# A change to a kernel

A Trainium2 kernel in raw Bass. Each change is traced through the code before it is run; then its result is given, and at the end why.

## The inputs

From the reference program:

~~~python
kernel_name = 'mk_gnn_preln_d4_gnn_r16_1c521f'
~~~

The reference program's inputs, by name, type and shape:

~~~text
x: float32 [3125, 256]
src: int32 [103125]
dst: int32 [103125]
edge_attr_18: float32 [103125, 18]
edge_attr_64: float32 [103125, 64]
edge_type_8: int32 [103125]
edge_weight: float32 [103125]
L0_gnn_Wqkv: float32 [256, 512]
L0_gnn_bqkv: float32 [512]
L0_gnn_Wk_rpe: float32 [18, 128]
L0_gnn_bk_rpe: float32 [128]
L0_gnn_Wq_rpe: float32 [18, 128]
L0_gnn_bq_rpe: float32 [128]
L1_gnn_Wq: float32 [256, 256]
L1_gnn_bq: float32 [256]
L1_gnn_Wk: float32 [256, 256]
L1_gnn_bk: float32 [256]
L1_gnn_Wv: float32 [256, 256]
L1_gnn_bv: float32 [256]
L1_gnn_We: float32 [64, 32]
L1_gnn_be: float32 [32]
L1_gnn_Wo: float32 [256, 256]
L1_gnn_bo: float32 [256]
L1_gnn_ln1_g: float32 [256]
L1_gnn_ln1_b: float32 [256]
L1_gnn_ln2_g: float32 [256]
L1_gnn_ln2_b: float32 [256]
L1_gnn_W1: float32 [256, 1024]
L1_gnn_b1: float32 [1024]
L1_gnn_W2: float32 [1024, 256]
L1_gnn_b2: float32 [256]
L1_gnn_alpha: float32 [1]
L1_gnn_beta: float32 [1]
L2_gnn_weight: float32 [8, 256, 256]
L2_gnn_gamma: float32 [256]
L2_gnn_beta: float32 [256]
L3_gnn_W: float32 [256, 256]
L3_gnn_attn_l: float32 [4, 64]
L3_gnn_attn_r: float32 [4, 64]
L3_gnn_bias: float32 [256]
~~~

## The kernel

This version passes the check below. Parts that the changes do not touch are left out, as marked.

~~~python
from contextlib import ExitStack, contextmanager
import concourse.bass as bass
from concourse import mybir
F32 = mybir.dt.float32
BF16 = mybir.dt.bfloat16
I32 = mybir.dt.int32
ALU = mybir.AluOpType
ACT = mybir.ActivationFunctionType
AX_X = mybir.AxisListType.X
P = 128
N, DIM, E = 3125, 256, 103125
BN = P - 2
# ... lines 13 to 15 left out
G = 8
# ... lines 17 to 20 left out
T = 856
STEPS = T // G
PAIRS = G // 2
BUFS, BUFS2 = 4, 6
# ... lines 25 to 34 left out
GROUP = 5
# ... lines 36 to 45 left out
        self.kind, self.heads, self.order = kind, heads, order
        self.q_width, self.koff = q_width, koff
# ... lines 48 to 118 left out
def sort_all(nc, C, A, x, by_src, by_dst, projected, kv0, q0):
    ps = C.psum
# ... lines 121 to 125 left out
    H = projected.shape[1]
# ... lines 127 to 131 left out
    def at(j, b):
        return lambda k, o: j * (ROUND * k) + (b * k + o)
# ... lines 134 to 150 left out
    with phase(nc, "sort") as ph:
# ... lines 152 to 174 left out
        behind = ph.sbuf("behind", [NB, T // 2])
# ... lines 176 to 181 left out
        earlier = ph.sbuf("earlier", [P, 2, P], BF16)
# ... lines 183 to 281 left out
        def lay_out(dve, O, counts, done):
# ... lines 283 to 294 left out
            dve.tensor_scalar(behind[:], duo_f[:], end_row[:], None, ALU.is_ge).then_inc(starts_ready, 1)
# ... lines 296 to 302 left out
        def lay_out_sums(pe, done):
# ... lines 304 to 306 left out
            pe.transpose(ps[:, 2, 0:NB], hist[:], C.ident[0:NB, 0:NB]).then_inc(sums, 1)
            pe.matmul(ps[0:1, 3, 0:T // 2], C.ones[0:NB, 0:1], behind[:], start=True, stop=True).then_inc(sums, 1)
        with ph.block() as block:
# ... lines 310 to 406 left out
            def _(act):
                def stage(j, b):
# ... lines 409 to 411 left out
                    act.copy(feat_out[:, u], ps[:, 2 + u, 0:HALF * 2 * H].rearrange("p (c w) -> p c w", c=G)).then_inc(feat_staged, 1)
                def take(j, b):
                    act.wait_ge(feat_turned, at(j, b)(1, 1))
                    act.copy(feat_t[:, b % 2], ps[:, 4 + b % 2, :].rearrange("p (i e) -> p i e", i=HALF)).then_inc(feat_taken, 1)
# ... lines 416 to 428 left out
        def scatter(K, attr_dram, words, beside):
# ... lines 430 to 449 left out
            with ph.block() as block:
# ... lines 451 to 468 left out
                def _(pool):
                    pool.wait_ge(O.blanked, 16)
                    def body(j, b, ahead, tail):
                        pool.wait_ge(words_ready, at(j, b)(1, 1))
                        pool.wait_ge(attrs_in[b // 2], j * 16 + (32 if tail else 16))
                        for d in range(PAIRS):
                            pool.wait_ge(pos_ready, at(j, b)(PAIRS, d + 1))
# ... lines 476 to 483 left out
                def _(act):
                    act.copy(table[0:NB, 0, :], starts[:]).then_inc(table_ready, 1)
                    beside.scalar_start(act)
                    def keys(j, b):
# ... lines 488 to 490 left out
                        act.copy(halves[:, u, :, 1], K.lo_b[:, cols]).then_inc(seg_ready, 1)
                    def turn(j, b, h):
                        act.wait_ge(turned, at(j, b)(2, h + 1))
                        act.copy(hot_hi_t[0:NB, b % 2, 4 * h:4 * h + 4, :], ps[0:NB, 0, :].rearrange("k (c e) -> k c e", c=4)
                                 ).then_inc(turned_copied, 1)
                    def record_words(j, b):
# ... lines 497 to 499 left out
                        for w, src, whole in words:
                            last = act.copy((reci if whole else rec)[:, b, :, O.words[w]], src[:, cols])
# ... lines 502 to 506 left out
                    def body(j, b, ahead, tail):
                        n = at(j, b)
                        for d in range(PAIRS):
                            act.wait_ge(table_moved, n(PAIRS, d + 1))
                            act.wait_ge(looked_up, n(G, 2 * d))
                            act.copy(table[0:NB, (d + 1) % 2, :], ps[0:NB, TABLE, 0:P]).then_inc(table_ready, 1)
                            if ahead and d == 0:
                                if not opening(j, b, 1):
                                    act.wait_ge(pos_ready, n(PAIRS, 0))
# ... lines 516 to 561 left out
                def _(pe):
                    pe.matmul(ps[:, TABLE, 0:P], C.zeros_b[:], C.zeros_b[:], start=True, stop=False, skip_group_check=True)
                    pe.matmul(ps[0:NB, TABLE, 0:P], C.ident[0:NB, 0:NB], starts[:], start=False, stop=False, skip_group_check=True)
# ... lines 565 to 586 left out
                    def body(j, b, ahead, tail):
                        n, u = at(j, b), b % 2
                        pe.wait_ge(turned_copied, n(2, 2))
                        for d in range(PAIRS):
                            pe.wait_ge(table_ready, n(PAIRS, d + 1))
# ... lines 592 to 609 left out
        class FirstPass:
# ... lines 611 to 638 left out
            def tensor(cls, pe, j, b, d, tail):
                if d == PAIRS - 1 and not opening(j, b, 1):
# ... lines 641 to 683 left out
        class SecondPass:
# ... lines 685 to 731 left out
            def tensor(pe, j, b, d, tail):
                if tail or b != 2:
                    return
                if d == 0:
                    pe.wait_ge(cur_ready, j + 1)
                    pe.wait_ge(qkv_staged, j * 2)
                    for k in range(2):
                        last = pe.transpose(ps[:, SPARE, P * k:P * k + P], cur[:, P * k:P * k + P], C.ident[:])
# ... lines 740 to 752 left out
            def scalar(act, j, b, d, tail):
# ... lines 754 to 762 left out
                if b == 2 and d == 1:
                    act.wait_ge(cur_turned, j + 1)
                    act.copy(cur_t[:], ps[:, SPARE, 0:2 * P].rearrange("p (k e) -> p k e", k=2)).then_inc(cur_copied, 1)
# ... lines 766 to 773 left out
        with ph.block() as block:
            @block.sync
            def _(sp):
                with nc.allow_non_contiguous_dma(reason="one word per tile"):
                    for i, K in enumerate(keys_of):
                        O = K.order
# ... lines 780 to 798 left out
            def _(pe):
                for i, K in enumerate(keys_of):
                    pe.wait_ge(cont_step, 2 * i + 2)
                    for k in range(TB):
                        last = pe.matmul(ps[:, 2 * i + k // 4, P * (k % 4):P * (k % 4) + P],
                                         K.order.cont_key[:, k:k + 1].to_broadcast([P, P]), C.ident[:], start=True, stop=True)
# ... lines 805 to 807 left out
def make_constants(nc, ctx):
    def sb(name, shape, dt=F32):
        return ctx.enter_context(nc.sbuf_tensor(name, shape, dt))
    C = Consts()
    C.psum = ctx.enter_context(nc.psum_tensor("banks", [P, 8, 512], F32))
    C.ident, C.ident_b = sb("ident", [P, P]), sb("ident_b", [P, P], BF16)
    C.lower, C.upper = sb("lower", [P, P]), sb("upper", [P, P])
    C.ones, C.to_next = sb("ones", [P, P]), sb("to_next", [P, P])
    C.zeros_b = sb("zeros_b", [P, P], BF16)
    C.iota, C.iota_i, C.iota_b = sb("iota", [P, P]), sb("iota_i", [P, P], I32), sb("iota_b", [P, P], BF16)
    C.columns, C.minus_p = sb("columns", [P, 2, P]), sb("minus_p", [P, 1])
    C.far_blank = sb("far_blank", [P, DIM + 2 * MOST_HEADS])
    C.far_blanked = nc.alloc_semaphore("far_blanked")
    return C
def make_order(nc, ctx, label, attrs, width, **words):
    def sb(name, shape, dt=F32):
        return ctx.enter_context(nc.sbuf_tensor(f"{label}_{name}", shape, dt))
    O = Order(label, attrs, width, **words)
    O.rec = nc.dram_tensor(f"{label}_records", (EP, width), F32, kind="Internal").ap()
# ... lines 827 to 830 left out
    O.blanked = nc.alloc_semaphore(f"{label}_blanked")
    return O
def blocks_of(eng, O, j, b, bufs):
    word = eng.value_load(O.duo_block[0:1, bass.ds(j * bufs + b, 1)])
    return [((word >> (5 * m)) & 31).with_bounds(min_val=0, max_val=NB - 1) for m in range(PAIRS)]
def edge_layer(nc, C, L, label, tab, q, acc, weights):
    kind, H, O, koff = L.kind, L.heads, L.order, L.koff
    MW, OW, ps = L.msg_width, L.out_width, C.psum
    word0 = 0 if kind < 3 else O.attrs
    RW = O.width - word0
    seg, lo, idx = (O.words[w] - word0 for w in ("seg", "lo", "idx"))
    HG = G * H
    dh = DIM // H
    QW = L.q_width
    DU = PAIRS if kind < 3 else 1
# ... lines 846 to 852 stand in the diff
    HELD = 4
    ROUNDS = -(-STEPS // UNROLL)
    FINAL = STEPS - (ROUNDS - 1) * UNROLL
    def at(j, b):
        return lambda k, o: j * (UNROLL * k) + (b * k + o)
    def size(j):
        return FINAL if isinstance(j, int) and j == ROUNDS - 1 else UNROLL
    def first_steps(j, b, n):
        return isinstance(j, int) and j * UNROLL + b < n
    def before(j, b, lag):
        if b >= lag:
            return j, b - lag
        return None if isinstance(j, int) and j == 0 else (j - 1, UNROLL + b - lag)
    def after(j, b, lead):
        if b + lead < size(j):
            return j, b + lead
        return None if isinstance(j, int) and j == ROUNDS - 1 else (j + 1, b + lead - UNROLL)
    def turn_of(j, b):
        return j * (UNROLL // BUFS) + b // BUFS
# ... lines 872 to 880 left out
    def lagging(j, b, lag):
        if b < size(j):
            return before(j, b, lag)
        return (j, b - lag) if b - lag < FINAL else None
    with phase(nc, label) as ph:
        rec = ph.sbuf("rec", [P, UNROLL, G, RW])
        reci = rec[:].bitcast(I32)
        kv = ph.sbuf("kv", [P, BUFS, G, koff + OW])
        hot = ph.sbuf("hot", [P, 2, G, P])
        hot_t = ph.sbuf("hot_t", [P, 2, G, P], HOT)
# ... lines 891 to 896 left out
        pen = ph.sbuf("pen", [HG, 3, P + 1])
        run_max = ph.sbuf("run_max", [HG, P])
        seg_max = ph.sbuf("seg_max", [HG, P])
        last_max = ph.sbuf("last_max", [HG, P])
        below = ph.sbuf("below", [HG, P])
        expo = ph.sbuf("expo", [HG, P])
        score = ph.sbuf("score", [P, G, H])
        score_raw = ph.sbuf("score_raw", [P, G, H])
        pair_sums = ph.sbuf("pair_sums", [P, HELD, PAIRS, OW])
# ... lines 906 to 909 left out
        if kind == 3:
            q_left = ph.sbuf("q_left", [P, NB, H])
            q_parts = ph.sbuf("q_parts", [P, NB, 3, H], BF16)
            right = ph.sbuf("right", [P, G, H])
# ... lines 914 to 916 left out
        gathered = [[ph.sem(f"gathered{b}{h}") for h in range(2)] for b in range(BUFS)]
# ... lines 918 to 925 left out
        edges_used = ph.sem("edges_used")
        score_done = ph.sem("score_done")
        score_turned = ph.sem("score_turned")
        below_done = ph.sem("below_done")
# ... lines 930 to 939 left out
        sums_copied = ph.sem("sums_copied")
        ends_out = ph.sem("ends_out")
        added = ph.sem("added")
# ... lines 943 to 948 left out
        with ph.block() as block:
            @block.sync
            def _(sp):
# ... lines 952 to 961 left out
                def body(j, b):
# ... lines 963 to 965 left out
                    if not first_steps(j, b, UNROLL):
# ... lines 967 to 971 left out
            def _(pool):
                if kind == 0:
                    pool.memset(w_attr[:], 0.0).then_inc(cleared, 1)
                def body(j, b):
                    r = b % BUFS
                    pool.wait_ge(rec_in[b // LOAD], j * 16 + 16)
                    if not first_steps(j, b, BUFS):
                        pool.wait_ge(summed, at(j, b)(PAIRS, PAIRS) - BUFS * PAIRS)
                    pool.sem_inc(gathers_begun, 1)
                    for c in range(G):
                        pool.indirect_dma_start(kv[:, r, c, 0:koff + DIM], None, tab,
# ... lines 983 to 986 left out
            def _(pe):
# ... lines 988 to 991 left out
                def spread_lo(j, b, h):
# ... lines 993 to 997 left out
                    elif not first_steps(j, b, 1):
# ... lines 999 to 1003 left out
                def front(j, b):
# ... lines 1005 to 1009 left out
                    if not first_steps(j, b, 3):
                        if kind == 0:
                            pe.wait_ge(below_done, n(1, 1) - 3)
                        if kind < 3:
                            pe.wait_ge(tail_copied, n(1, 1) - 3)
                    if kind == 0:
                        for u in range(2):
                            pe.transpose(ps[0:K, 0, P * u:P * u + P],
                                         rec[:, b, 4 * u:4 * u + 4, :].rearrange("p c w -> p (c w)"), C.ident[:])
                    pe.matmul(ps[0:HG, SEG_BANK, 0:P], seg_wide[:].rearrange("p g h -> p (g h)"), C.to_next[:],
                              start=True, stop=True).then_inc(front_turned, 1)
                def expand(j, b, pairs):
                    n = at(j, b)
                    blocks = blocks_of(pe, O, j, b, UNROLL)
                    if kind == 3:
# ... lines 1025 to 1031 stand in the diff
                    for m in pairs:
                        bank = BANKS[(PAIRS * b + m) % 3]
                        out = ps[:, bank, :].rearrange("p (c w) -> p c w", c=2)
                        rows = q[:, bass.ds(blocks[m], 1), :].rearrange("p o w -> p (o w)")
                        if not (isinstance(j, int) and j == 0 and PAIRS * b + m < 3):
                            pe.wait_ge(edges_used, n(PAIRS, m) - 2)
# ... lines 1038 to 1041 left out
                            pe.matmul(ps[:, bank, :], attr_t[:, b % 2, m // 2, :], w_attr[:, u:u + 2, :].rearrange("k c w -> k (c w)"),
                                      start=True, stop=False, skip_group_check=True)
                        for c in range(2):
                            last = pe.matmul(out[:, c, 2 * P - QW:2 * P], hot_t[:, b % 2, 2 * m + c, :], rows, start=(kind == 1),
                                             stop=(kind == 1 or c == 1), skip_group_check=True)
                        last.then_inc(at_edges, 1)
                def turn_scores(j, b):
                    n = at(j, b)
                    pe.wait_ge(score_done, n(1, 1))
                    ahead = after(j, b, 2)
                    if ahead and kind == 0:
                        pe.wait_ge(front_copied, at(*ahead)(1, 1))
                    if not first_steps(j, b, 1):
                        pe.wait_ge(below_done, n(1, 0))
                    pe.sem_inc(turns_begun, 1)
                    pe.transpose(ps[0:HG, 4, P:2 * P], score[:].rearrange("p g h -> p (g h)"), C.ident[:]).then_inc(score_turned, 1)
                def turn_back(j, b):
                    n = at(j, b)
                    pe.wait_ge(exp_done, n(1, 1))
                    pe.wait_ge(max_kept, n(1, 1))
                    ahead = after(j, b, 2)
                    if ahead and kind == 1:
                        pe.wait_ge(front_copied, at(*ahead)(1, 1))
                    if not first_steps(j, b, 1):
                        pe.wait_ge(tail_copied, n(1, 0))
                    pe.sem_inc(turns_begun, 1)
                    pe.transpose(ps[:, 0, 2 * P:2 * P + HG], expo[:], C.ident[0:HG, 0:HG])
                    pe.transpose(ps[:, 0, 2 * P + HG:2 * P + 2 * HG], last_max[:], C.ident[0:HG, 0:HG]).then_inc(exp_turned, 1)
                def sums(j, b, h):
                    n = at(j, b)
                    if h == 0:
# ... lines 1073 to 1082 stand in the diff
                def with_past(j, b, m):
                    n = at(j, b)
                    block = blocks_of(pe, O, j, b, UNROLL)[m]
                    if not (first_steps(j, b, 1) and m == 0):
                        pe.wait_ge(acc_kept, n(PAIRS, m))
                    pe.matmul(ps[:, 6 + m % 2, 0:OW], C.ident[0:BN, :],
# ... lines 1089 to 1094 left out
                def body(j, b):
                    inside = b < size(j)
                    older, oldest = lagging(j, b, 1), lagging(j, b, 2)
                    ahead, beyond = (after(j, b, 1), after(j, b, 2)) if inside else (None, None)
                    if inside:
                        expand(j, b, (2,))
                    if older:
                        turn_scores(*older)
                    if oldest:
                        sums(*oldest, 0)
                        if kind == 1:
                            with_past(*oldest, 0)
                    if inside:
                        expand(j, b, (3,))
                    if oldest and kind == 1:
                        with_past(*oldest, 1)
                    if ahead:
                        spread_lo(*ahead, 1)
                    if older:
                        turn_back(*older)
                    if ahead:
                        expand(*ahead, (0,))
                    if oldest:
                        sums(*oldest, 1)
                        if kind == 1:
                            with_past(*oldest, 2)
# ... lines 1121 to 1124 left out
                    if oldest and kind == 1:
                        with_past(*oldest, 3)
                def body_by_heads(j, b):
                    inside = b < size(j)
                    older, oldest = lagging(j, b, 1), lagging(j, b, 2)
                    ahead, beyond = (after(j, b, 1), after(j, b, 2)) if inside else (None, None)
                    if older:
                        turn_scores(*older)
                    if oldest:
                        sums(*oldest, 0)
# ... lines 1135 to 1138 left out
                    if older:
                        if oldest:
                            pe.wait_ge(msg_done, at(*oldest)(2, 2))
                        turn_back(*older)
                    if oldest:
                        sums(*oldest, 1)
# ... lines 1145 to 1149 left out
            def _(act):
                ends_rows = C.ends[0:T, 0:OW].rearrange("(i q) w -> q i w", q=2)
                def columns(j, b):
                    act.wait_ge(rec_in[b // LOAD], j * 16 + 16)
                    act.copy(lo_b[:], rec[:, b, :, lo])
                    act.copy(seg_wide[:], rec[:, b, :, seg:seg + 1].to_broadcast([P, G, H])).then_inc(cols_ready, 1)
# ... lines 1156 to 1159 left out
                def hot_rows(j, b, h):
                    n = at(j, b)
                    if not first_steps(j, b, 2):
                        act.wait_ge(at_edges, n(DU, 0) - DU)
                    act.wait_ge(lo_apart, n(2, h + 1))
                    act.activation(hot_t[:, b % 2, 4 * h:4 * h + 4, :], apart[:, 4 * h:4 * h + 4, :], ACT.Relu, bias=1.0, scale=-1.0
                                   ).then_inc(hot_t_ready, 1)
                def front(j, b):
                    n = at(j, b)
                    act.wait_ge(front_turned, n(1, 1))
                    if not first_steps(j, b, 3):
                        act.wait_ge(max_kept, n(1, 0) - 2)
                    last = act.mul(pen[:, b % 3, 1:P], ps[0:HG, SEG_BANK, 1:P], BIG)
                    if kind == 0:
                        if not first_steps(j, b, 2):
                            act.wait_ge(at_edges, n(DU, 0) - DU)
                        last = act.copy(attr_t[:, b % 2], ps[0:K, 0, 0:2 * P].rearrange("k (h e) -> k h e", h=2))
                    last.then_inc(front_copied, 1)
                def one_hot(j, b, between=None):
# ... lines 1179 to 1183 left out
                    if between:
                        move_sums(*between, (2,))
                    if not first_steps(j, b, 2):
                        act.wait_ge(summed, n(PAIRS, 0) - PAIRS)
                    act.wait_ge(off_ready, n(1, 1))
                    act.activation(hot[:, b % 2], off[:], ACT.Relu, bias=1.0, scale=-1.0).then_inc(hot_ready, 1)
                def exponentials(j, b):
                    act.wait_ge(below_done, at(j, b)(1, 1))
                    act.activation(expo[:], below[:], ACT.Exp).then_inc(exp_done, 1)
                def tails(j, b):
                    act.wait_ge(exp_turned, at(j, b)(1, 1))
                    act.copy(kv[:, b % BUFS, :, koff + DIM:koff + OW].rearrange("p c (i h) -> p i c h", i=2),
                             ps[:, 0, 2 * P:2 * P + 2 * HG].rearrange("p (i c h) -> p i c h", i=2, c=G)).then_inc(tail_copied, 1)
                def move_sums(j, b, pairs):
                    n = at(j, b)
                    if 0 in pairs and b % HELD == 0:
                        act.wait_ge(ends_out, j * (UNROLL // HELD * 16) + b // HELD * 16)
                    blocks = blocks_of(act, O, j, b, UNROLL) if kind == 1 else None
                    for m in pairs:
                        act.wait_ge(summed, n(PAIRS, m + 1))
                        if kind == 1:
                            act.copy(acc[:, bass.ds(blocks[m], 1), :].rearrange("p o w -> p (o w)"), ps[:, 6 + m % 2, 0:OW]
                                     ).then_inc(acc_kept, 1)
                            act.copy(pair_sums[ENDS:P, b % HELD, m, :], ps[ENDS:P, 6 + m % 2, 0:OW]).then_inc(sums_copied, 1)
# ... lines 1208 to 1214 stand in the diff
                        act.dma_start(ends_rows[:, bass.ds(at(j, b + 1 - held)(PAIRS, 0), held * PAIRS), :],
                                      pair_sums[BN:P, 0:held].rearrange("p s m w -> p (s m) w")).then_inc(ends_out, 16)
                act.wait_ge(dve_set, 2)
                columns(0, 0)
                for h in range(2):
                    part(0, 0, h)
                front(0, 0)
                for h in range(2):
                    hot_rows(0, 0, h)
                columns(0, 1)
                def body(j, b):
                    inside = b < size(j)
                    older, oldest = lagging(j, b, 1), lagging(j, b, 2)
                    ahead, beyond = (after(j, b, 1), after(j, b, 2)) if inside else (None, None)
                    if ahead:
                        part(*ahead, 0)
                        if kind == 3:
                            part(*ahead, 1)
                        front(*ahead)
                        hot_rows(*ahead, 0)
                        if kind == 3:
# ... lines 1236 to 1242 stand in the diff
                        hot_rows(*ahead, 1)
                    if beyond:
                        columns(*beyond)
                    if older and kind < 3:
                        tails(*older)
                    if older:
                        one_hot(*older, oldest if kind == 1 else None)
                    elif oldest and kind == 1:
                        move_sums(*oldest, (2,))
# ... lines 1252 to 1258 stand in the diff
            @block.vector
            def _(dve):
                dve.memset(acc[:], 0.0).then_inc(dve_set, 1)
                dve.memset(pen[:], -BIG).then_inc(dve_set, 1)
                dve.wait_ge(dve_set, 2)
# ... lines 1264 to 1277 left out
                def place(j, b):
                    n = at(j, b)
                    if not first_steps(j, b, 2):
                        dve.wait_ge(off_ready, n(1, 0) - 1)
                    dve.wait_ge(placed, n(2, 1))
                    dve.scalar_tensor_tensor(out=column[:, b % 2, :], in0=tied[:], scalar=float(BN), in1=rec[:, b, :, lo],
                                             op0=ALU.mult, op1=ALU.max).then_inc(placed, 1)
                def scan(j, b, beside):
                    n = at(j, b)
                    behind = pen[:, b % 3]
                    dve.wait_ge(score_turned, n(1, 1))
                    dve.wait_ge(front_copied, n(1, 1))
                    sc_t = ps[0:HG, 4, P:2 * P]
                    dve.tensor_tensor_scan(run_max[:], behind[:, 0:P], sc_t, -BIG, ALU.add, ALU.max).then_inc(scanned, 1)
                    if beside:
                        tie(*beside)
                    dve.wait_ge(scanned, n(2, 1))
                    dve.tensor_tensor_scan(seg_max[:, ::-1], behind[:, 1:P + 1][:, ::-1], run_max[:, ::-1], -BIG,
                                           ALU.add, ALU.max).then_inc(scanned, 1)
                    if beside:
                        place(*beside)
                    dve.wait_ge(scanned, n(2, 2))
                    dve.wait_ge(exp_turned, n(1, 0))
                    dve.tensor_tensor(below[:], sc_t, seg_max[:], ALU.subtract).then_inc(below_done, 1)
                    dve.scalar_tensor_tensor(out=last_max[:], in0=behind[:, 1:P + 1], scalar=0.0, in1=seg_max[:],
                                             op0=ALU.is_lt, op1=ALU.mult).then_inc(max_kept, 1)
                def add_sums(j, b, blocks, m):
                    n = at(j, b)
                    dve.wait_ge(sums_copied, n(PAIRS, m + 1))
                    if not (first_steps(j, b, 1) and m == 0):
                        dve.wait_ge(added, n(PAIRS, m))
                    rows = acc[:, bass.ds(blocks[m], 1), :].rearrange("p o w -> p (o w)")
                    dve.tensor_tensor(rows, pair_sums[:, b % HELD, m, :], rows, ALU.add).then_inc(added, 1)
                def weigh(j, b, h):
                    if h == 0:
                        dve.wait_ge(tail_copied, at(j, b)(1, 1))
                    t, r = slice(4 * h, 4 * h + 4), b % BUFS
                    v4 = kv[:, r, t, koff:koff + DIM].rearrange("p c (h d) -> p c h d", h=H)
                    exps = kv[:, r, t, koff + DIM:koff + MW]
                    if kind == 3:
                        exps = ps[:, 0, 2 * P:2 * P + HG].rearrange("p (c h) -> p c h", h=H)[:, t]
                    dve.tensor_tensor(v4, v4, bc(exps, dh), ALU.mult).then_inc(msg_done, 1)
                def bank_of(b, m):
                    return ps[:, BANKS[(PAIRS * b + m) % 3], :].rearrange("p (c w) -> p c w", c=2)
                def key_half(j, b, h):
# ... lines 1323 to 1329 stand in the diff
                        for m in (2 * h, 2 * h + 1):
                            k2 = kv[:, r, 2 * m:2 * m + 2, 0:QW]
                            dve.wait_ge(at_edges, n(PAIRS, m + 1))
                            dve.tensor_tensor(k2, bank_of(b, m)[:, :, 0:QW], k2, ALU.add).then_inc(keyed, 1)
                    if kind == 1:
                        t = slice(4 * h, 4 * h + 4)
                        k4 = kv[:, r, t, 0:QW].rearrange("p c (h d) -> p c h d", h=H)
                        ep = rec[:, b, t, 0:dh].unsqueeze(2).to_broadcast([P, 4, H, dh])
                        dve.tensor_tensor(k4, k4, ep, ALU.add).then_inc(keyed, 1)
                def multiply_half(j, b, h):
                    n, r = at(j, b), b % BUFS
                    for m in (2 * h, 2 * h + 1):
                        k2 = kv[:, r, 2 * m:2 * m + 2, 0:QW]
                        dve.wait_ge(keyed, n(keyed_links, m + 1 if kind == 0 else h + 1))
                        dve.wait_ge(at_edges, n(PAIRS, m + 1))
                        by = bank_of(b, m)[:, :, QW:2 * QW] if kind == 0 else bank_of(b, m)
                        dve.tensor_tensor(k2, by, k2, ALU.mult).then_inc(edges_used, 1)
                def finish_scores(j, b, between):
                    n, r = at(j, b), b % BUFS
                    if kind == 3:
                        dve.wait_ge(edges_used, n(1, 1))
                        dve.tensor_tensor(score_raw[:], kv[:, r, :, 0:H], right[:], ALU.add).then_inc(keyed, 1)
# ... lines 1352 to 1354 left out
                        dve.wait_ge(score_turned, n(1, 0))
                        dve.scalar_tensor_tensor(out=score[:], in0=score_raw[:], scalar=0.2, in1=score_raw[:],
                                                 op0=ALU.mult, op1=ALU.max).then_inc(score_done, 1)
                        return
                    dve.wait_ge(edges_used, n(PAIRS, PAIRS))
                    products = kv[:, r, :, 0:QW].rearrange("p g (h d) -> p g h d", h=H)
                    if kind == 0:
                        dve.wait_ge(score_turned, n(1, 0))
                        dve.tensor_reduce(score[:], products, AX_X, ALU.add).then_inc(score_done, 1)
# ... lines 1364 to 1366 left out
                    dve.tensor_reduce(score_raw[:], products, AX_X, ALU.add).then_inc(keyed, 1)
# ... lines 1368 to 1370 left out
                    dve.wait_ge(score_turned, n(1, 0))
                    wt = rec[:, b, :, O.words["weight"]:O.words["weight"] + 1].to_broadcast([P, G, H])
                    dve.tensor_tensor(score[:], score_raw[:], wt, ALU.mult).then_inc(score_done, 1)
                def body(j, b):
                    inside = b < size(j)
                    older, oldest, gone = (lagging(j, b, lag) for lag in (1, 2, 3))
                    if kind == 1:
                        gone = None
                    here = (j, b) if inside else None
                    last_add = (lambda: add_sums(*gone, blocks, 3)) if gone else None
                    if inside:
                        key_half(j, b, 0)
                    blocks = blocks_of(dve, O, *gone, UNROLL) if gone else None
                    if gone and kind > 0:
                        add_sums(*gone, blocks, 0)
                    if inside and kind < 3:
                        multiply_half(j, b, 0)
                    if oldest:
                        weigh(*oldest, 0)
                    if gone:
                        add_sums(*gone, blocks, 1 if kind > 0 else 0)
                    if older:
                        scan(*older, here)
# ... lines 1394 to 1396 left out
                    if gone and kind == 0:
                        add_sums(*gone, blocks, 1)
                    if inside:
                        key_half(j, b, 1)
                    if gone and kind > 0:
                        add_sums(*gone, blocks, 2)
                    if inside and kind < 3:
                        multiply_half(j, b, 1)
                    if oldest:
                        weigh(*oldest, 1)
                    if gone and kind == 0:
                        add_sums(*gone, blocks, 2)
                    if inside:
                        finish_scores(j, b, last_add)
                    elif gone:
# ... lines 1412 to 1414 left out
def relation_sums(nc, C, O, label, tab, acc):
# ... lines 1416 to 1418 left out
    ps = C.psum
    BUFS = BUFS2
    UNROLL = 2 * BUFS
    SETS = 3
# ... lines 1423 to 1426 left out
    def at(j, b):
        return lambda k, o: j * (UNROLL * k) + (b * k + o)
    def opening(j, b, n):
        return isinstance(j, int) and j * UNROLL + b < n
    def turn_of(j, b):
        return j * (UNROLL // BUFS) + b // BUFS
# ... lines 1433 to 1438 left out
    def sum_of(b, m):
        return ps[:, 2 * (b % SETS) + m // 2, DIM * (m % 2):DIM * (m % 2) + DIM]
    with phase(nc, label) as ph:
        rec = ph.sbuf("rec", [P, UNROLL, G, RW])
        reci = rec[:].bitcast(I32)
        rows = ph.sbuf("rows", [P, BUFS, G, DIM])
        hot = ph.sbuf("hot", [P, SETS, G, P])
        cleared = ph.sem("cleared")
        rec_in = [ph.sem(f"rec_in{i}") for i in range(UNROLL // LOAD)]
        gathered = [[ph.sem(f"gathered{b}{h}") for h in range(2)] for b in range(BUFS)]
# ... lines 1449 to 1451 left out
        added = ph.sem("added")
        with ph.block() as block:
# ... lines 1454 to 1466 left out
            def _(pool):
                def body(j, b, ahead):
                    r = b % BUFS
                    pool.wait_ge(rec_in[b // LOAD], j * 16 + 16)
                    if not opening(j, b, BUFS):
                        pool.wait_ge(step_summed, at(j, b)(1, 1) - BUFS)
# ... lines 1473 to 1479 left out
            def _(pe):
                def body(j, b, ahead):
                    n = at(j, b)
                    if not opening(j, b, SETS):
                        pe.wait_ge(added, n(PAIRS, 0) - (SETS - 1) * PAIRS)
                    pe.wait_ge(hot_ready, n(1, 1))
                    for m in range(PAIRS):
                        if m % 2 == 0:
                            pe.wait_ge(gathered[b % BUFS][m // 2], turn_of(j, b) * 64 + 64)
                        for c in (2 * m, 2 * m + 1):
                            last = pe.matmul(sum_of(b, m), hot[:, b % SETS, c, :], rows[:, b % BUFS, c, :],
# ... lines 1491 to 1494 left out
            def _(dve):
                dve.tensor_copy(ps[:, IOTA, 0:P], C.iota[:]).then_inc(cleared, 1)
                dve.wait_ge(cleared, 1)
                def one_hot(j, b):
                    if not opening(j, b, SETS):
                        dve.wait_ge(step_summed, at(j, b)(1, 1) - SETS)
                    dve.wait_ge(rec_in[b // LOAD], j * 16 + 16)
                    dve.tensor_tensor(hot[:, b % SETS], ps[:, IOTA, 0:P].unsqueeze(1).to_broadcast([P, G, P]), bc(rec[:, b, :, lo], P),
# ... lines 1503 to 1507 left out
                def body(j, b, ahead):
# ... lines 1509 to 1518 left out
                    for m in range(PAIRS):
                        if not (opening(j, b, 1) and m == 0):
                            dve.wait_ge(added, n(PAIRS, m))
                        part = acc[:, bass.ds(blocks[m], 1), :].rearrange("p o w -> p (o w)")
                        dve.tensor_tensor(part, sum_of(b, m), part, ALU.add).then_inc(added, 1)
                steps(dve, body)
class Parts:
    def __init__(self, ph, L, far_dram):
        H, OW = L.heads, L.out_width
        self.far_dram = far_dram
        self.conts = ph.sbuf("conts", [P, TB, OW])
        self.same = ph.sbuf("same", [P, TRI, P])
        self.sums = ph.sbuf("sums", [P, TB, OW])
# ... lines 1532 to 1536 left out
        self.far = ph.sbuf("far", [P, NB, OW])
# ... lines 1538 to 1563 left out
        H = L.heads
# ... lines 1565 to 1583 left out
def move_parts(act, C, L, S):
    for k in range(TB):
        act.wait_ge(S.conts_summed, k + 1)
        act.copy(S.sums[:, k, 0:L.msg_width], C.psum[:, FAR_BANKS[k % len(FAR_BANKS)], 0:L.msg_width]).then_inc(S.sums_ready, 1)
# ... lines 1588 to 1592 left out
        pool.indirect_dma_start(S.far_dram, bass.IndirectOffsetOnAxis(ap=S.row_i[:, k:k + 1], axis=0), S.sums[:, k, :], None
                                ).then_inc(S.far_out, 16)
# ... lines 1595 to 1619 left out
def group_maxima(dve, L, S, home, g):
    H, MW = L.heads, L.msg_width
# ... lines 1622 to 1627 left out
def group_scales(dve, L, S, home, has_edges, g):
    H, MW = L.heads, L.msg_width
# ... lines 1630 to 1643 left out
def group_join(dve, L, S, home, g, done, extra=0):
    H = L.heads
# ... lines 1646 to 1668 left out
def split_parts(nc, C, L, ph, S, beside=Alone):
    H, O, MW, OW, ps = L.heads, L.order, L.msg_width, L.out_width, C.psum
    dh = DIM // H
    with ph.block() as block:
# ... lines 1673 to 1683 left out
        def _(sp):
            sp.wait_ge(S.cleared, 1)
            sp.dma_start(S.conts[:, 0:TB - 1, 0:OW],
                         C.ends[0:(TB - 1) * P, 0:OW].rearrange("(b p) w -> p b w", p=P)).then_inc(S.conts_in, 16)
            sp.dma_start(S.conts[0:TLAST, TB - 1, 0:OW], C.ends[(TB - 1) * P:T, 0:OW]).then_inc(S.conts_in, 16)
# ... lines 1689 to 1755 left out
        last = dve.bn_aggr(out=M.moments[:, b, :], in_=M.stats[:, b, :])
# ... lines 1757 to 1768 left out
def join_and_project(nc, C, L, label, far_dram, home, x, tables, x_kept, h_kept, ln, weights, key_bias, q_scale, heads):
    ps, O = C.psum, L.order
# ... lines 1771 to 1773 left out
    with phase(nc, label) as ph:
        S = Parts(ph, L, far_dram)
# ... lines 1776 to 1839 left out
        with ph.block() as block:
# ... lines 1841 to 1888 left out
            def _(act):
                def copy_turned(t, i):
# ... lines 1891 to 1896 left out
                    act.copy(hn_t[:, b % 2], ps[:, TURNED + b % 2, 0:2 * P].rearrange("p (k e) -> p k e", k=2)).then_inc(turned_copied, 1)
# ... lines 1898 to 1972 left out
def join_and_forward(nc, C, L, label, far_dram, home, x, rel, x_kept, h_kept, out_w, out_b, alpha_dram, ln, w1, b1, w2, b2, beta_dram, rel_w):
    ps, O = C.psum, L.order
# ... lines 1975 to 1983 left out
    with phase(nc, label) as ph:
        S = Parts(ph, L, far_dram)
# ... lines 1986 to 2043 left out
        with ph.block() as block:
# ... lines 2045 to 2195 left out
            def _(act):
                readers = []
                def copy_turned(multiplied, value):
# ... lines 2199 to 2202 left out
                    act.copy(turned_t[:, t % 3], ps[:, TURNED + t % 2, 0:2 * P].rearrange("p (k e) -> p k e", k=2)).then_inc(turned_copied, 1)
# ... lines 2204 to 2220 left out
                def evacuate(b):
                    for c in range(CHUNKS):
# ... lines 2223 to 2226 left out
                        act.copy(stage[:, n % SLOTS, :], ps[:, CHUNK_BANK[c], :]).then_inc(staged, 1)
# ... lines 2228 to 2301 left out
def batch_norm_and_tables(nc, C, label, agg, x, right, feat, gamma_dram, beta_dram, w_dram, att_l_dram, att_r_dram):
    ps = C.psum
    H = att_l_dram.shape[0]
# ... lines 2305 to 2307 left out
    with phase(nc, label) as ph:
# ... lines 2309 to 2338 left out
        added = ph.sem("added")
# ... lines 2340 to 2352 left out
        with ph.block() as block:
            @block.gpsimd
            def _(pool):
# ... lines 2356 to 2359 left out
                for b in range(NB):
                    pool.wait_ge(staged, b + 1)
                    pool.tensor_copy(right[:, b, :], stage[:, b % 3, H + DIM:WIDE]).then_inc(right_kept, 1)
# ... lines 2363 to 2405 left out
            def _(act):
# ... lines 2407 to 2422 left out
                def copy_turned(b):
# ... lines 2424 to 2426 left out
                    act.copy(h_t[:, b % 2], ps[:, TURNED + b % 2, 0:2 * P].rearrange("p (k e) -> p k e", k=2)).then_inc(turned_copied, 1)
                def evacuate(b):
# ... lines 2429 to 2432 left out
                    act.copy(stage[:, b % 3, :], ps[:, PRODUCT + b % 4, 0:WIDE]).then_inc(staged, 1)
# ... lines 2434 to 2445 left out
            def _(dve):
# ... lines 2447 to 2479 left out
                for s in range(GROUPS + 2):
                    g = s - 1
                    here, there = slice(GROUP * s, GROUP * s + GROUP), slice(GROUP * g, GROUP * g + GROUP)
                    behind = slice(GROUP * (s - 2), GROUP * (s - 1))
                    if s < GROUPS:
                        dve.tensor_tensor(agg[:, here, :], agg[:, here, :], wide(coef[:, 1, :], GROUP), ALU.mult).then_inc(scaled, 1)
                    if 0 <= g < GROUPS:
                        dve.wait_ge(added, g + 1)
# ... lines 2488 to 2490 left out
                    if s < GROUPS:
                        dve.wait_ge(scaled, s + 1)
                        dve.tensor_tensor(x[:, here, :], x[:, here, :], agg[:, here, :], ALU.add).then_inc(added, 1)
# ... lines 2494 to 2498 left out
                    if s >= 2:
                        dve.wait_ge(root_done, s - 1)
                        dve.reciprocal(root[:, 2, behind], root[:, 1, behind]).then_inc(inverse_ready, 1)
# ... lines 2502 to 2508 left out
def combine(nc, C, L, label, far_dram, home, target, bias_dram, out):
    O = L.order
    with phase(nc, label) as ph:
        S = Parts(ph, L, far_dram)
# ... lines 2513 to 2561 left out
def build(nc, A, out):
    with ExitStack() as ctx:
        C = make_constants(nc, ctx)
        by_src = make_order(nc, ctx, "by_src", 18, 24, one=18, seg=19, lo=20, idx=21)
        by_dst = make_order(nc, ctx, "by_dst", 32, 40, seg=32, lo=33, idx=34, rel=35, weight=36)
        C.orders = (by_src, by_dst)
# ... lines 2568 to 2571 left out
        C.ends = table("ends", TB * P, DIM + 2 * MOST_HEADS)
        C.far_tables = [(heads, table(f"far{i}", FAR_ROWS + TB * P, DIM + 2 * heads))
                        for i, heads in enumerate((16, 8, A["L3_gnn_attn_l"].shape[0]))]
# ... lines 2575 to 2578 left out
        with nc.sbuf_tensor("acc0", [P, NB, L.out_width], F32) as acc:
            with nc.sbuf_tensor("q0", [P, NB, P], F32) as q:
# ... lines 2581 to 2589 left out
        with nc.sbuf_tensor("acc1", [P, NB, L.out_width], F32) as acc:
# ... lines 2591 to 2599 left out
        with nc.sbuf_tensor("right3", [P, NB, H3], F32) as right:
            with nc.sbuf_tensor("agg2", [P, NB, DIM], F32) as agg:
# ... lines 2602 to 2604 left out
            with nc.sbuf_tensor("acc3", [P, NB, L.out_width], F32) as acc:
# ... lines 2606 to 2628 left out
~~~

## The check

Each version is built for the chip and then run in the instruction-level simulator with its race detector on. The run must end, and the outputs must be finite and agree with the reference within bounds. A version can fail by a data race, a semaphore race, a deadlock, NaN or inf, wrong values, a read of memory that it has not written, or a refusal by the build. The simulator fills memory that was never written with NaN and refuses most reads of bytes that still belong to an earlier tile.

## Change 1, to the kernel above

~~~diff
--- before.py
+++ after.py
@@ -846,7 +846,8 @@
     HOT = F32 if kind < 3 else BF16
     BANKS = (1, 2, 5)
     LO_BANKS = (3, 3) if kind < 3 else (3, 2)
-    SEG_BANK = {0: 4, 1: 0, 3: 5}[kind]
+    SEG_BANK = {0: 4, 1: 0, 3: 4}[kind]
+    SUM_BANKS = (6, 7) if kind < 3 else (6, 7, 1, 5)
     UNROLL = 12
     LOAD = 4
     ENDS = 96
@@ -1025,7 +1026,7 @@
                         pe.wait_ge(hot_t_ready, n(2, 2))
                         pe.wait_ge(edges_used, n(1, 0))
                         for c in range(G):
-                            last = pe.matmul(ps[:, 1, 3 * H * c:3 * H * c + 3 * H], hot_t[:, b % 2, c, :],
+                            last = pe.matmul(ps[:, 0, 3 * H * c:3 * H * c + 3 * H], hot_t[:, b % 2, c, :],
                                              q_parts[:, bass.ds(blocks[c // 2], 1)].rearrange("p o i h -> p (o i h)"), start=True, stop=True)
                         last.then_inc(at_edges, 1)
                         return
@@ -1073,10 +1074,10 @@
                         pe.wait_ge(hot_ready, n(1, 1))
                     pe.wait_ge(msg_done, n(2, h + 1))
                     for m in (2 * h, 2 * h + 1):
-                        if not (first_steps(j, b, 1) and m < 2):
-                            pe.wait_ge(sums_copied, n(PAIRS, m) - 1)
+                        if not (first_steps(j, b, 1) and m < len(SUM_BANKS)):
+                            pe.wait_ge(sums_copied, n(PAIRS, m) - (len(SUM_BANKS) - 1))
                         for c in (2 * m, 2 * m + 1):
-                            last = pe.matmul(ps[:, 6 + m % 2, 0:OW], hot[:, b % 2, c, :], kv[:, b % BUFS, c, koff:koff + OW],
+                            last = pe.matmul(ps[:, SUM_BANKS[m % len(SUM_BANKS)], 0:OW], hot[:, b % 2, c, :], kv[:, b % BUFS, c, koff:koff + OW],
                                              start=(c % 2 == 0), stop=(kind != 1 and c % 2 == 1))
                         if kind != 1:
                             last.then_inc(summed, 1)
@@ -1208,7 +1209,7 @@
                             continue
                         if not first_steps(j, b, 1):
                             act.wait_ge(added, n(PAIRS, m) - (PAIRS - 1))
-                        act.copy(pair_sums[:, b % HELD, m, :], ps[:, 6 + m % 2, 0:OW]).then_inc(sums_copied, 1)
+                        act.copy(pair_sums[:, b % HELD, m, :], ps[:, SUM_BANKS[m % len(SUM_BANKS)], 0:OW]).then_inc(sums_copied, 1)
                     if PAIRS - 1 in pairs and (b % HELD == HELD - 1 or b == size(j) - 1):
                         held = b % HELD + 1
                         act.wait_ge(sums_copied, n(PAIRS, PAIRS))
@@ -1236,7 +1237,7 @@
                             hot_rows(*ahead, 1)
                     if older:
                         exponentials(*older)
-                    if oldest:
+                    if oldest and kind < 3:
                         move_sums(*oldest, (0, 1))
                     if ahead and kind < 3:
                         part(*ahead, 1)
@@ -1252,7 +1253,7 @@
                     if older and kind == 3:
                         tails(*older)
                     if oldest:
-                        move_sums(*oldest, (3,) if kind == 1 else (2, 3))
+                        move_sums(*oldest, ((2, 3), (3,), None, range(PAIRS))[kind])
                 steps(act, body)
                 drained(body)
                 act.wait_ge(ends_out, -(-STEPS // HELD) * 16)
@@ -1323,7 +1324,7 @@
                     n, r = at(j, b), b % BUFS
                     if kind == 3 and h == 0:
                         dve.wait_ge(at_edges, n(1, 1))
-                        dve.tensor_reduce(right[:], ps[:, 1, 0:3 * HG].rearrange("p (g i h) -> p g h i", g=G, i=3), AX_X, ALU.add
+                        dve.tensor_reduce(right[:], ps[:, 0, 0:3 * HG].rearrange("p (g i h) -> p g h i", g=G, i=3), AX_X, ALU.add
                                           ).then_inc(edges_used, 1)
                     dve.wait_ge(gathered[r][h], turn_of(j, b) * 64 + 64)
                     if kind == 0:
~~~

### Trace

1. The diff, in order.
 - Hunk 1: `SEG_BANK` for kind 3 goes from PSUM bank 5 to bank 4; new tuple `SUM_BANKS`, (6, 7) for kinds 0 and 1, (6, 7, 1, 5) for kind 3.
 - Hunk 2: kind 3's `expand` writes bank 0, columns 0 to 3*HG, instead of bank 1; semaphore `at_edges`.
 - Hunk 3: `sums` takes its bank from `SUM_BANKS` and waits `sums_copied` at a distance of `len(SUM_BANKS) - 1`.
 - Hunk 4: `move_sums` reads that bank.
 - Hunk 5: the early `move_sums(*oldest, (0, 1))` is skipped for kind 3.
 - Hunk 6: the final `move_sums` takes (2, 3), (3,) or `range(PAIRS)` by kind.
 - Hunk 7: the vector engine's `tensor_reduce` into `right` reads bank 0.

2. Kinds 0 and 1 first. `len(SUM_BANKS)` is 2, so `m < 2`, distance 1 and `SUM_BANKS[m % 2]` = 6 + m % 2 are the old values. The tuple indexed by `kind` gives (2, 3) for kind 0 and (3,) for kind 1. Nothing changes there.

3. Kind 3, four sum banks. Pair m uses 6, 7, 1, 5. At step s the wait is `sums_copied >= 4s + m - 3`. Step 0: m < 4, no waits. Step 1, m=0: 1, which is step 0's copy of pair 0 in bank 6. Step 1, m=3: 4, step 0's pair 3 in bank 5. Step 106, m=2: 423, step 105's pair 2 (4*105+3). Each wait names the last reader of that bank. Banks 1 and 5 have no other printed user in kind 3: `expand` left bank 1, the segment matmul left bank 5, and `bank_of` is used only in `key_half` for kind 0 and in `multiply_half` for kinds below 3. This closes.

4. Does moving the copies to the end of ACT's body block anything? At body b ACT copies step b-2 after `tails(b-1)`. PE's `sums(b-2, 1)` follows `turn_back(b-1)`, whose inputs `exp_done` and `max_kept` do not need those copies. The copy of pair m at step s waits `added >= 4s + m - 3`, which is step s-1's pair m, done by DVE in body b through `add_sums(*gone, ...)` and `last_add`. DVE's `add_sums(b-3)` in body b needs copies from ACT's body b-1. PE's next `sums` waits come one body later. No cycle shows. The operands are legal: ACT and DVE read fp32 PSUM, PE writes it.

5. Bank 4 in kind 3. It now holds the segment row at columns 0 to 127 and the turned scores at P to 2P. Writers: PE `front` and PE `turn_scores`. Readers: ACT `act.mul(pen[...], ps[0:HG, SEG_BANK, 1:P], BIG)` and DVE `scan` (`sc_t` in bank 4). The columns are disjoint, but the Trainium skill's PSUM page says a collision is by bank and 32-partition quadrant, disjoint columns included. Both writes start at partition 0 and cover HG partitions, so the quadrants coincide.

6. Which waits keep the sharers apart? Kind 0 had this sharing and carries two guards: in `front`, `if kind == 0: pe.wait_ge(below_done, n(1, 1) - 3)`; in `turn_scores`, `if ahead and kind == 0: pe.wait_ge(front_copied, ...)`. Both exclude kind 3. The calls to `front` in `body_by_heads` are in omitted lines, so each possible place is tested.
 - It must precede `turn_back(older)` of body b for step b+1: ACT does `front(*ahead)` before `exponentials(*older)`, and `turn_back` waits `exp_done`. A later place would hang the passing code.
 - If, for step b+1, it stands between `turn_scores(b-1)` and `turn_back(b-1)`, PE writes bank 4 while DVE may be in `scan(b-1)` reading bank 4; the printed waits of `front` for kind 3 include none on `below_done`.
 - If it stands at the end of the body for `beyond`, take b=5: PE issues `front(7)` at the end of body 5, then `turn_scores(5)` in body 6 after `score_done >= 6`. ACT reads segment row 7 in its body 6, after whatever `tails(4)`, `one_hot(4)` and `move_sums(3)` remain of body 5. `score_done(5)` comes from DVE body 5 and does not depend on that read. PE can write bank 4 while ACT reads it.

7. Could another printed wait close the second case? `expand(6)` waits `hot_t_ready n(2, 2)` = 14, that is hot rows of step 6, which ACT makes in body 5, before its `front(7)`. The `front_copied` wait in DVE's `scan(4)` of body 5 is for step 4. `turn_scores(5)` has `below_done n(1, 0)` = 5, i.e. step 4's scan, which protects the score columns from DVE only. None reaches the copy of step 7.

8. Bank 0 in kind 3. It holds the turned exponentials at 2P onward, written by `turn_back`, read by ACT `tails` and, for kind 3, by DVE `weigh` (`exps = ps[:, 0, 2 * P:2 * P + HG]`). Now `expand` also writes it over all partitions. Its waits are `hot_t_ready n(2, 2)` and `edges_used n(1, 0)`, plus any in lines left out.
 - If `expand(b+1)` comes before `turn_back(b-1)`: `sums(b-2, 0)` has waited only for the first `msg_done`; DVE's `weigh(b-2, 1)` may still read bank 0. `edges_used >= b+1` is met at the very start of DVE's body b, before both `weigh` halves.
 - If it comes after `turn_back(b-1)`: `msg_done` covers DVE, but ACT's `tails(b-1)` waits `exp_turned` from that transpose and reads bank 0 while PE goes on to `expand`. `hot_t_ready` of step b+1 is incremented before `tails(b-1)` in ACT's order, so it does not cover that read.
 In both places a PE write and a reader of bank 0 are unordered on the printed waits.

9. Hunk 7 reads where `expand` writes, under `at_edges n(1, 1)`, so values are right. Yet `turn_back` can write bank 0 while DVE reduces it: its waits `exp_done`, `max_kept`, `tail_copied` and old `msg_done` belong to earlier steps, with none on `edges_used` for an `expand` issued ahead. This is one more exposure of the same sort.

10. Weighing. The four-bank rotation, the counts and the copy order hold; no deadlock or bad value is seen. The new sharing of banks 4 and 0 in kind 3 lacks the ordering that kind 0 carries explicitly, and every possible place of the omitted calls leaves one pair of engines open. The race detector should report a PSUM bank conflict in the kind 3 layer. The remaining doubt is an omitted wait that happens to cover all of them.

Verdict before the run: it fails with a data race (chance of passing: 10 in 100).

### Result

The version failed with a data race.

~~~text
PsumBankConflict: PSUM bank conflict (core 0): Activation READ(banks) and the earlier PE WRITE(banks) both use PSUM bank 4, partitions 0-31, and nothing orders them: the earlier instruction is PE instruction #19998 and engine Activation is only synchronized with PE instructions through #19997.
Prior Instruction I-38269 :  PE Matmult out=[dt.float32@banks_set+2176:[[4096, 32], [1, 128]]] in=[dt.float32@ident_set:[[128, 128], [1, 128]], dt.float32@edges3_score_set:[[32, 128], [1, 32]]] start_tensor_calc=True stop_tensor_calc=True is_transpose=True tile_size=(128, 32) tile_position=(0, 0)  update:S[edges3_score_turned]++1
Current Instruction I-41534 : ACT Activation wait:S[edges3_front_turned]>=3 out=[dt.float32@edges3_pen_set+259:[[387, 32], [1, 127]]] in=[dt.float32@banks_set+2049:[[4096, 32], [1, 127]], 0, 1000000000000000000000000000000, 0] func=ActivationFunctionType.Identity  update:S[edges3_front_copied]++1
~~~

## Trying a fix

Step 6, third place: PE #19998 is `turn_scores(0)`; ACT, waiting `front_turned` >= 3, reads row 2, synchronized only through #19997. `turn_scores` needs kind 0's `front_copied` wait, with ACT's `front` issued first. Steps 8 and 9 need `msg_done` before `expand`, `tail_copied` before the reduction.

~~~diff
--- before.py
+++ after.py
@@ -1026,4 +1026,6 @@
                         pe.wait_ge(hot_t_ready, n(2, 2))
                         pe.wait_ge(edges_used, n(1, 0))
+                        if not first_steps(j, b, 3):
+                            pe.wait_ge(msg_done, n(2, 0) - 4)
                         for c in range(G):
                             last = pe.matmul(ps[:, 0, 3 * H * c:3 * H * c + 3 * H], hot_t[:, b % 2, c, :],
@@ -1051,5 +1053,5 @@
                     pe.wait_ge(score_done, n(1, 1))
                     ahead = after(j, b, 2)
-                    if ahead and kind == 0:
+                    if ahead and kind != 1:
                         pe.wait_ge(front_copied, at(*ahead)(1, 1))
                     if not first_steps(j, b, 1):
@@ -1229,8 +1231,11 @@
                     ahead, beyond = (after(j, b, 1), after(j, b, 2)) if inside else (None, None)
                     if ahead:
+                        if kind == 3:
+                            front(*ahead)
                         part(*ahead, 0)
                         if kind == 3:
                             part(*ahead, 1)
-                        front(*ahead)
+                        else:
+                            front(*ahead)
                         hot_rows(*ahead, 0)
                         if kind == 3:
@@ -1325,4 +1330,6 @@
                     if kind == 3 and h == 0:
                         dve.wait_ge(at_edges, n(1, 1))
+                        if not first_steps(j, b, 2):
+                            dve.wait_ge(tail_copied, n(1, 0) - 1)
                         dve.tensor_reduce(right[:], ps[:, 0, 0:3 * HG].rearrange("p (g i h) -> p g h i", g=G, i=3), AX_X, ALU.add
                                           ).then_inc(edges_used, 1)
~~~

`turn_scores(b-1)` now follows the copy of row b+1. In bank 0, `expand(s)` follows `weigh(s-3, 1)`, and the reduction of step s follows `tails(s-2)`. This takes `expand` of the next step to stand before `turn_back`, likely from the left-out lines. A different place, or a hidden wait of `spread_lo` on the same step's `part`, could still race or deadlock. Chance of passing: 80 in 100.

The patched version passed the check.

The run bears out the `front_copied` wait and finds no deadlock in the patched order; it was not run on a chip. The patch cures the fault and keeps the change's four banks. It adds order: `turn_scores` waits for ACT's copy, `expand` for `weigh`, the reduction for `tails`. The bank 0 waits and the moved `front` rest on guesses at left-out lines, and no run tested them alone.

## Why change 1 failed

The deciding rule is in the Trainium skill's PSUM page: two engines may not touch one bank and 32-partition quadrant together, even at disjoint columns. Before the change kind 3's segment row had bank 5, apart from the turned scores in bank 4, so it needed no wait like kind 0's. That page measures such pairs colliding with error 1004, and colliding reads mostly returning wrong data, so on a chip the kernel could end with that error and wrong results (not run).

The trace in hindsight. Step 6 decided it: its third placement, `front` for `beyond` before `turn_scores`, fits the reported order, likely with steps 2 and 0 where it used 7 and 5. Step 7's counts recompute (14, and 5 for `below_done`). Step 3's 1, 4 and 423 also hold.

Steps 6, 8 and 9 rested on the left-out calls in `body_by_heads`. The result shows only that `front` for `beyond` is issued before the next body's `turn_scores`, not where in the body it stands. Step 9 holds only if `expand` is issued before `turn_back`; otherwise `exp_done` follows a scan that DVE runs after the reduce. The bank 0 faults of steps 8 and 9 were not reached by the failing run. The patched version keeps that sharing and passes with waits added for it, but no run shows that bank 0 fails without them. Step 4's finding of no cycle agrees with the patched version, which keeps the late copies and ran to the end.

To carry over. When a change moves PSUM data into a bank that is already in use, list every engine's accesses by bank and 32-partition quadrant, and check that waits order every two of them from different engines. A wait that makes the sharing safe for one `kind` may be switched off for the kind that now joins.
